# A change to a kernel

A Trainium2 kernel in raw Bass. Each change is traced through the code before it is run; then its result is given, and at the end why.

## The inputs

From the reference program:

~~~python
kernel_name = 'mk_gnn_resnorm_d4_gnn_r64_7ea764'
~~~

The reference program's inputs, by name, type and shape:

~~~text
x: float32 [50000, 96]
src: int32 [25000]
dst: int32 [25000]
edge_attr_17: float32 [25000, 17]
L0_gnn_W1: float32 [96, 17]
L0_gnn_b1: float32 [96]
L0_gnn_W2: float32 [96, 96]
L0_gnn_b2: float32 [96]
L0_gnn_Ws: float32 [96, 96]
L0_gnn_bs: float32 [96]
L0_gnn_Wn: float32 [96, 96]
L0_gnn_bn: float32 [96]
L3_gnn_W1: float32 [96, 96]
L3_gnn_b1: float32 [96]
L3_gnn_W2: float32 [96, 96]
L3_gnn_b2: float32 [96]
L3_gnn_prelu_a: float32 [96]
~~~

## The kernel

This version passes the check below. Parts that the changes do not touch are left out, as marked.

~~~python
from contextlib import ExitStack
import concourse.bass as bass
import numpy as np
from concourse import mybir
fp32 = mybir.dt.float32
bf16 = mybir.dt.bfloat16
i32 = mybir.dt.int32
ALU = mybir.AluOpType
ACT = mybir.ActivationFunctionType
AXX = mybir.AxisListType.X
N, E, D, ED = 50000, 25000, 96, 17
P = 128
U = 4
NT = -(-E // P)
GE = P * U
NGP = NT // U
NI = NGP
GF = E // GE
REST = E - GF * GE
CH = NT // 2
PAD = 65000.0
BIG = 1 << 20
TR = P * NT
LO = 256
HP = 98
NODES = HP * 2 * LO
MAGIC = 12582912.0
MF = 8
F_IN, F_OUT, F_SSTART, F_PD, F_L1 = range(5)
R_KEY, R_COL, R_CE, R_L1, R_CR, R_IC, R_OWN = range(7)
RG = 7
RO = 3
RA, RB, RW, RM = 2, 3, 2, 4
LAG = 12
HALF, FIRST = 25, 2
RECORDS_AT, SUMS_AHEAD = NGP, 3
# ... lines 37 to 42 stand in the diff
LOTS = (2,) * 10 + (3,) * 5 + (3, 4, 3, 4)
LOT_SENT = {"smooth": tuple((p, 0) for p in range(1, 16)) + ((15, 49),) * 2, "conv1": ((0, 49),) * 2}
LOT_LOADED = {"smooth": tuple((p, 42) for p in range(15)) + ((15, 12), (15, 24)), "conv1": ((0, 8), (0, 20))}
AHEAD = 60
EPS = 1e-5
GD = U * D
NP_ = 125
NJ = N // NP_
ZROWS = LO
K1, K2 = 10, 16
BETA = 0.9
THETA = BETA ** K1 + 0.1 * sum(BETA ** i for i in range(K1))
KAP = 1.0 + 0.1 / THETA
ROOTS = {
    "x1": (1.0, EPS),
    "x2": (1.0 + EPS / KAP ** 2, (EPS / KAP) ** 2),
    "x3": (1.0 + EPS * (KAP ** 2 + EPS) / (2 * KAP) ** 2, EPS ** 3 / (2 * KAP) ** 2),
    "twice": (1.0 + EPS / 4, EPS ** 2 / 4),
}
def slots_of(flat):
    return flat.rearrange("(g p u) -> p g u", p=P, u=U)
def by_group(x):
    return x.rearrange("p (g u) -> p g u", u=U)
def rows_of(table, g):
    return table[g * GE:(g + 1) * GE, :].rearrange("(p u) d -> p (u d)", u=U)
class Signal:
    def __init__(self, sem, first):
        self.sem, self.at = sem, first
class Chain:
    def __init__(self, eng, sem):
        self.eng, self.sem, self.n = eng, sem, 0
    def __call__(self, instruction):
        self.n += 1
        instruction.then_inc(self.sem, 1)
        self.eng.wait_ge(self.sem, self.n)
class Tail:
# ... lines 79 to 152 left out
    def seen(self, eng, n, offset):
# ... lines 154 to 156 left out
        stepped = self.p.shared("pass_stepped")
# ... lines 158 to 162 left out
    def h1_before(self, n):
        return sum(self.slots(k) for k in range(n))
# ... lines 165 to 305 left out
class Program:
    def __init__(self, nc, ctx, ins, out):
        self.nc, self.ctx, self.i, self.out = nc, ctx, ins, out
        self.counters, self.fresh, self.locals = {}, [], []
        self.filled = [self.sem(f"group_filled{r}") for r in range(RG)]
        self.groups = 0
    def sem(self, name):
        return self.ctx.enter_context(self.nc.semaphore(name))
# ... lines 314 to 321 left out
    def shared(self, name, dma=False, pool_dma=False):
        if name not in self.counters:
            self.counters[name] = Signal(self.sem(name), 0 if pool_dma else 16 if dma else 1)
            if not pool_dma:
                self.fresh.append(self.counters[name])
        return self.counters[name]
# ... lines 328 to 331 left out
    def fills(self, q):
        return self.filled[(self.groups + q) % RG]
    def full(self, q):
        return 16 * U * ((self.groups + q) // RG + 1)
    def dram(self, name, shape, dt=fp32):
        return self.nc.dram_tensor(name, shape, dt).ap()
    def build(self):
# ... lines 339 to 401 left out
        self.lot_in, self.lot_out = ([self.sem(f"lot_{n}{k}") for k in range(2)] for n in ("in", "out"))
# ... lines 403 to 522 left out
                pe.wait_ge(identity, 2)
                pe.wait_ge(cast, 1)
                for c in range(2):
                    nc.tensor.transpose(self.bank[c][0:CH, 0:P], self.src_f[:, c * CH:(c + 1) * CH],
                                        self.ident[:, :]).then_inc(turned, 1)
    def histograms(self):
        nc, i = self.nc, self.i
        T = self.T
        SK, JOIN, R8 = 3, 25, 2 * U
        with ExitStack() as s:
            def tmp(name, shape, dt=fp32):
                return s.enter_context(nc.sbuf_tensor(name, shape, dt))
            dig_i = tmp("dig_i", [P, NT], i32)
            dig_t = tmp("dig_t", [P, NT], i32)
            hi, lo = [tmp(f"hi{k}", [P, NT]) for k in range(2)], [self.lo_s, tmp("lo_d", [P, NT])]
            iota_hi = tmp("iota_hi", [P, 2 * HP], bf16)
            iota_lo = tmp("iota_lo", [P, LO], bf16)
            zeros = tmp("zeros", [P, 2 * LO], bf16)
            oh = [[tmp(f"oh{k}{u}", [P, 2 * HP], bf16) for u in range(R8)] for k in range(2)]
            ol = [[tmp(f"ol{k}{u}", [P, LO], bf16) for u in range(R8)] for k in range(2)]
            snap = [tmp(f"snap{u}", [HP, 4 * LO], bf16) for u in range(SK)]
            hist = [self.bank[0][0:HP, :], self.bank[1][0:HP, :]]
            const, zeroed, chain, digit, onehot, counted, rounded, split, joined = (
                self.local(f"hist_{n}") for n in ("const", "zeroed", "chain", "digit", "onehot", "counted", "rounded",
                                                  "split", "joined"))
            kept = [self.local(f"hist_kept{k}") for k in range(SK)]
            block = s.enter_context(nc.Block())
            @block.gpsimd
            def _(pool):
                self.start(pool)
                nc.gpsimd.iota(iota_hi[:, :], pattern=[[1, 2], [2, HP]], base=0, channel_multiplier=0,
                               allow_small_or_imprecise_dtypes=True).then_inc(const, 1)
                nc.gpsimd.iota(iota_lo[:, :], pattern=[[1, LO]], base=0, channel_multiplier=0,
# ... lines 556 to 563 stand in the diff
                            in_offset=bass.IndirectOffsetOnAxis(ap=self.src_i[:, t:t + 1], axis=0),
                        ).then_inc(self.fills(g), 16)
            @block.sync
            def _(sp):
                for g in range(NGP):
                    sp.wait_ge(split, g + 1)
                    sp.dma_start(self.snaps[g], snap[g % SK][:, :]).then_inc(kept[g % SK], 16)
                    if g % 2 == 0:
                        some = slice(g // 2 * (N // JOIN), (g // 2 + 1) * (N // JOIN))
                        sp.dma_start(self.both_t[some, 0:D], i["x"][some, :]).then_inc(joined, 16)
                for k in range(SK):
                    sp.wait_ge(kept[k], 16 * len(range(k, NGP, SK)))
                sp.wait_ge(joined, 16 * JOIN)
            @block.vector
            def _(dve):
                v = nc.vector
                link = Chain(dve, chain)
                def onehots(g):
                    if g >= 2:
                        dve.wait_ge(counted, g - 1)
                    for t in range(g * U, (g + 1) * U):
                        for k in (1, 0):
                            v.tensor_scalar(oh[k][t % R8][:, :], iota_hi[:, :], hi[k][:, t:t + 1], None, ALU.is_equal)
                            last = v.tensor_scalar(ol[k][t % R8][:, :], iota_lo[:, :], lo[k][:, t:t + 1], None,
                                                   ALU.is_equal)
                        last.then_inc(onehot, 1)
                def remainder(g):
                    dve.wait_ge(rounded, g + 1)
                    v.tensor_tensor(out=snap[g % SK][:, 2 * LO:4 * LO], in0=hist[0], in1=snap[g % SK][:, 0:2 * LO],
                                    op=ALU.subtract).then_inc(split, 1)
                for k, key in enumerate((self.src_f, self.key_d)):
                    link(v.tensor_copy(dig_i[:, :], key[:, :]))
# ... lines 596 to 632 left out
    def rank_edges(self):
# ... lines 634 to 638 left out
        with ExitStack() as s:
# ... lines 640 to 662 left out
            stat, mv = tmp("row_stat", [NP_, U * 6]), [tmp(f"row_mv{k}", [NP_, U * 2]) for k in range(SK)]
            sc, of = ([tmp(f"row_{n}{k}", [NP_, 2 * U]) for k in range(SK)] for n in ("scale", "shift"))
            const, chain, ohts, looked, nears, fars, met = (
                self.local(f"rank_{n}") for n in ("const", "chain", "ohts", "looked", "nears", "fars", "met"))
            rows_in_ = [self.local(f"rank_rows{b}") for b in range(2)]
            snapped = [self.local(f"rank_snapped{k}") for k in range(RN)]
            R = {n: self.local(f"row_{n}") for n in (
                "ones", "turned", "copied", "product", "added", "stats", "rooted", "scaled", "normed")}
            G = {n: self.local(f"edge_{n}") for n in ("turned", "copied", "hidden", "rect", "product", "gated")}
            el = [self.local(f"edge_landed{k}") for k in range(RE)]
            xl = [self.local(f"row_landed{k}") for k in range(XR)]
            astored = [self.local(f"row_stored{k}") for k in range(XA)]
            bstored = [self.local(f"row_last{k}") for k in range(XR)]
            xrows = i["x"].rearrange("(p j) d -> p (j d)", p=NP_)
            x1rows = self.x1t[TR:TR + N, :].rearrange("(p j) d -> p (j d)", p=NP_)
            x3rows = self.x3d.rearrange("(p j) d -> p (j d)", p=NP_)
            LAST = max(JN, 2 * NI) + 6
            messages = self.groups - NGP
            block = s.enter_context(nc.Block())
            @block.gpsimd
            def _(pool):
                nc.gpsimd.iota(iota_lo[:, :], pattern=[[1, LO]], base=0, channel_multiplier=0,
                               allow_small_or_imprecise_dtypes=True).then_inc(const, 1)
                nc.gpsimd.iota(iota_p[:, :], pattern=[[1, 2]], base=0, channel_multiplier=2,
                               allow_small_or_imprecise_dtypes=True).then_inc(const, 1)
                nc.gpsimd.memset(earlier[:, :], 1.0).then_inc(const, 1)
                pool.wait_ge(const, 3)
                nc.gpsimd.affine_select(out=earlier[:, GE - P:GE], in_=earlier[:, GE - P:GE], compare_op=ALU.is_gt,
                                        fill=0.0, base=0, pattern=[[-1, P]], channel_multiplier=1).then_inc(const, 1)
                for k, (index, of_, into, groups) in enumerate((
                        (self.src_i, self.meta, self.ms, NGP), (self.dst_i, self.both_t, rows_in, BOTH_FIRST))):
                    if k:
# ... lines 695 to 702 stand in the diff
                                in_offset=bass.IndirectOffsetOnAxis(ap=index[:, t:t + 1], axis=0),
                            ).then_inc(self.fills(q), 16)
            @block.sync
            def _(sp):
                def load(n):
                    b, rows = n % 2, slice(n * U, (n + 1) * U)
                    sp.dma_start(hb[:, b, :], self.hrow[rows, :].rearrange("t q -> (t q)").partition_broadcast(HP)
                                 ).then_inc(rows_in_[b], 16)
                    sp.dma_start(sbr[:, b, :], self.srow[rows, :].rearrange("t q -> (t q)").partition_broadcast(P)
                                 ).then_inc(rows_in_[b], 16)
                def load_snap(n):
                    if n >= RN:
                        sp.wait_ge(looked, (n - RN + 1) * U)
                    sp.dma_start(snap[n % RN][:, :], self.snaps[n]).then_inc(snapped[n % RN], 16)
                def load_edge(n):
                    if n >= RE:
                        sp.wait_ge(G["turned"], n - RE + 1)
                    rows = min(GE, E - n * GE) // U
                    sp.dma_start(ea[n % RE][0:rows, :],
                                 i["ea"][n * GE:n * GE + rows * U, :].rearrange("(p u) c -> p (u c)", u=U)
                                 ).then_inc(el[n % RE], 16)
                def load_x(n):
                    if n >= XR:
                        sp.wait_ge(bstored[n % XR], 16 * (n // XR))
                    sp.dma_start(X[n % XR], xrows[:, n * GD:(n + 1) * GD]).then_inc(xl[n % XR], 16)
                def store_rows(m):
                    sp.wait_ge(R["normed"], m + 1)
                    sp.dma_start(x1rows[:, m * GD:(m + 1) * GD], A[m % XA]).then_inc(astored[m % XA], 16)
                    sp.dma_start(x3rows[:, m * GD:(m + 1) * GD], X[m % XR]).then_inc(bstored[m % XR], 16)
                load(0)
                load_snap(0)
                load_edge(0)
# ... lines 735 to 757 left out
            def _(dve):
# ... lines 759 to 812 left out
                def gate(n):
                    dve.wait_ge(G["product"], n + 1)
                    dve.wait_ge(self.filled[(messages + n) % RG], 16 * U * ((messages + n) // RG + 1))
# ... lines 816 to 970 left out
    def node_records(self):
        nc = self.nc
        with ExitStack() as s:
            def tmp(name, shape, dt=fp32):
                return s.enter_context(nc.sbuf_tensor(name, shape, dt))
            M = 2 * LO
            deg = [tmp(f"deg{k}", [HP, M]) for k in range(2)]
            cum, end, place, mask = (tmp(n, [HP, M]) for n in ("cum", "end", "place", "mask"))
# ... lines 979 to 1002 left out
            def _(dve):
# ... lines 1004 to 1006 left out
                for k in range(2):
# ... lines 1008 to 1013 left out
                    link(nc.vector.tensor_scalar(end[:, :], cum[:, :], off[:, 0:1], -1.0, ALU.add, ALU.add))
                    link(nc.vector.tensor_single_scalar(mask[:, :], deg[k][:, :], 0.5, op=ALU.is_gt))
                    if k == 0:
                        link(nc.vector.scalar_tensor_tensor(out=place[:, :], in0=end[:, :], scalar=float(ZROWS),
# ... lines 1018 to 1020 left out
                    else:
                        link(nc.vector.tensor_mul(record[:, :, F_PD], end[:, :], mask[:, :]))
                    link(nc.vector.tensor_copy(record[:, :, (F_OUT, F_IN)[k]], deg[k][:, :]))
                    if k == 0:
                        link(nc.vector.scalar_tensor_tensor(out=record[:, :, F_SSTART], in0=end[:, :], scalar=1.0,
# ... lines 1026 to 1033 left out
    def prepare(self):
# ... lines 1035 to 1037 left out
        with ExitStack() as s:
# ... lines 1039 to 1044 left out
            blank = tmp("blank_record", [TR + U - E, MF])
            xt = [tmp(f"prep_xt{k}", [D + 2, GE]) for k in range(2)]
            at_ = [tmp(f"prep_at{k}", [D, GE]) for k in range(2)]
            MR = 3
            masks = [tmp(f"prep_mask{k}", [D, GE], bf16) for k in range(MR)]
            stat = tmp("prep_stat", [P, U * 6])
            mv = tmp("prep_mv", [P, U * 2])
            mean = [tmp(f"prep_mean{k}", [P, U]) for k in range(2)]
            sc, of = ([tmp(f"prep_{n}{k}", [P, 2 * U]) for k in range(2)] for n in ("scale", "shift"))
            S = {n: self.local(f"prep_{n}") for n in (
                "blanked", "made", "inner", "const", "roots", "rooted", "scanned", "stepped", "acopied", "aadded",
                "astats", "arooted", "ascaled", "anormed", "astored", "blank_stored")}
            masked = [self.local(f"prep_masked{k}") for k in range(MR)]
            cont = tmp("cont_s", [P, NT], bf16)
            none = tmp("none_s", [1, 1], bf16)
            seg = tmp("seg_c", [P, NT]), tmp("seg_e", [P, NT])
            got, after = ms, record
            key = got[:, :, R_KEY]
            got_in, linked = self.local("order_landed"), self.local("order_linked")
            def cols(x, g):
                return x[:, g * GD:(g + 1) * GD]
            def own(g):
                return rows_in[:, g * U:(g + 1) * U, 0:D]
            def by_row(x):
                return x.rearrange("p (u d) -> p u d", d=D)
            def scattered(eng):
                for q in range(3 * NGP - RG, 3 * NGP):
                    eng.wait_ge(self.fills(q), self.full(q))
            stage = s.enter_context(ExitStack())
            block = stage.enter_context(nc.Block())
            @block.gpsimd
            def _(pool):
# ... lines 1077 to 1083 stand in the diff
                            in_offset=bass.IndirectOffsetOnAxis(ap=self.dst_i[:, t:t + 1], axis=0),
                        ).then_inc(self.fills(q), 16)
                pool.wait_ge(S["blank_stored"], 16)
                for g in range(NGP):
# ... lines 1088 to 1094 stand in the diff
                            out=self.rec[0:TR, :], out_offset=bass.IndirectOffsetOnAxis(ap=row[:, t:t + 1], axis=0),
                            in_=record[:, t, :], in_offset=None, bounds_check=TR - 1,
                            oob_is_err=False).then_inc(self.fills(q), 16)
                scattered(pool)
            @block.sync
            def _(sp):
                sp.wait_ge(S["blanked"], 1)
                sp.dma_start(self.rec[E:TR + U, :], blank[:, :]).then_inc(S["blank_stored"], 16)
                def load_mask(g):
                    if g >= MR:
                        sp.wait_ge(S["scanned"], g - MR + 1)
                    sp.dma_start(masks[g % MR][:, :], self.mask_d[g * GE:(g + 1) * GE].partition_broadcast(D)
                                 ).then_inc(masked[g % MR], 16)
                def order_in():
                    scattered(sp)
                    for to, k in ((got, 0), (after, 1)):
                        sp.dma_start(to[:, :, :].rearrange("p (g u) f -> p g (u f)", u=U),
                                     self.rec[k:k + TR, :].rearrange("(g p u) f -> p g (u f)", p=P, u=U)).then_inc(got_in, 16)
                def order_out():
                    sp.wait_ge(linked, 1)
                    with nc.allow_non_contiguous_dma(reason="four numbers of each partition"):
                        sp.dma_start(slots_of(self.mask_s[1:TR + 1]), by_group(cont[:, :])).then_inc(self.order_masked, 16)
                with nc.allow_non_contiguous_dma(reason="one number"):
                    sp.dma_start(self.mask_s[0:1].rearrange("(p u) -> p u", p=1), none[:, :]).then_inc(self.order_masked, 16)
                for g in range(NGP + 5):
                    if g < NGP:
                        load_mask(g)
                    if g == RECORDS_AT:
                        order_in()
                    if g == RECORDS_AT + 4:
                        order_out()
                    m = g - 5
                    if 0 <= m < NGP:
                        sp.wait_ge(S["anormed"], m + 1)
                        sp.dma_start(rows_of(self.x1t, m), cols(T, m)).then_inc(S["astored"], 16)
                        sp.dma_start(by_row(rows_of(self.tab2, m)), own(m)).then_inc(S["astored"], 16)
                sp.wait_ge(S["astored"], 32 * NGP)
            @block.tensor
            def _(pe):
# ... lines 1134 to 1140 left out
                def turn_own(g):
                    q = NGP + g
                    pe.wait_ge(self.fills(q), self.full(q))
# ... lines 1144 to 1168 left out
            def _(act):
                a_ = nc.scalar
                def root(n, r, second, spread, done):
# ... lines 1172 to 1175 left out
                    a_.activation(sc[k][0:r, U:2 * U], var, ACT.Sqrt, bias=self.eps[second][0:r, :],
                                  scale=ROOTS[second][0]).then_inc(done, 1)
# ... lines 1178 to 1205 left out
            def _(dve):
# ... lines 1207 to 1232 left out
                def sums(g):
                    dve.wait_ge(S["stepped"], g + 3)
                    x = cols(T, g)
                    link(v.scalar_tensor_tensor(out=by_row(x), in0=by_row(self.bank[4 + g % 2][:, 0:GD]), scalar=0.0,
                                                in1=own(g), op0=ALU.max, op1=ALU.add))
# ... lines 1238 to 1254 left out
                for g in range(NGP + 3):
                    if g in (0, FIRST):
                        part = g // FIRST
                        landed = NGP + (NGP if part else HALF)
                        for q in range(landed - RG, landed):
                            dve.wait_ge(self.fills(q), self.full(q))
# ... lines 1261 to 1279 left out
            done, self.locals = self.locals, []
            @block.gpsimd
            def _(pool):
                for handle in done:
# ... lines 1284 to 1297 left out
        self.locals = done
# ... lines 1299 to 1335 left out
        link(v.tensor_tensor(out=self.own2[:, h], in0=a, in1=md[:, h, F_PD], op=ALU.add))
        link(v.tensor_copy(record[:, h, R_KEY], self.src_f[:, h]))
        link(v.tensor_copy(record[:, h, R_COL], md[:, h, F_PD]))
        link(v.tensor_copy(record[:, h, R_L1], md[:, h, F_L1]))
        dve.wait_ge(S["rooted"], part + 1)
        link(v.reciprocal(self.dinv_e[:, h], ra))
        link(v.reciprocal(self.dinv_d[:, h], rb))
        link(v.tensor_single_scalar(self.root_d[:, h], rb, 1.0 / 9.0, op=ALU.mult))
        link(v.tensor_tensor(out=self.both[:, h], in0=self.dinv_d[:, h], in1=self.root_d[:, h], op=ALU.add))
        link(v.tensor_copy(record[:, h, R_IC], rc))
        link(v.reciprocal(re, re))
        link(v.tensor_single_scalar(record[:, h, R_CR], re, BETA, op=ALU.mult))
        link(v.reciprocal(rd, rd))
        link(v.tensor_copy(record[:, h, R_CE], rd))
    def passes(self, name, mode):
        nc, i = self.nc, self.i
        K = {"power": K1, "smooth": K2}.get(mode, 1)
        power, smooth, conv = mode == "power", mode == "smooth", mode in ("conv1", "conv2")
        out_rows = mode == "conv2"
        looped = not conv
        tables = {"power": self.tab1, "smooth": self.tab2}.get(mode)
        table_at = 2 * TR if smooth else ZROWS
        first = {"power": self.x1t[:, :], "smooth": self.tab2[0:2 * TR, :], "conv1": self.x3t, "conv2": self.h1t}[mode]
        index0 = {"power": self.col_i, "smooth": self.first_i}.get(mode, self.l3)
        later = self.l1 if power else self.l2
        segments = self.mask_s if power else self.mask_d
        before = {"power": self.col_c, "smooth": self.dinv_e}[mode] if looped else None
        names = ("scaled", "stepped", "scanned", "summed", "made", "ready", "kept", "inner", "stats", "rooted",
                 "inverted", "normed", "copied", "active")
        sig = {n: self.shared(f"pass_{n}") for n in names}
        (scaled, stepped, scanned, summed, made, ready, kept, inner, stats, rooted, inverted, normed, copied,
         active) = (sig[n] for n in names)
# ... lines 1368 to 1374 stand in the diff
        final = K - 1
        steps_of = NGP + (5 if conv else 1)
        late = 1 if conv else 0
        def back_at(g):
            return g + 2 if g + 2 < NGP else g + 1
        def backs(g):
            return [j for j in range(max(0, g - 2), min(g, NGP)) if back_at(j) == g]
        def updated(g):
            return [j for j in range(max(0, g - 3), min(g, NGP)) if back_at(j) + 1 == g]
        def step(eng, p, g):
            eng.wait_ge(stepped.sem, stepped.at + p * steps_of + g + 1)
        def step_back(eng, q):
            step(eng, q // NGP, back_at(q % NGP))
        def group(x, g):
            return x[:, g * GD:(g + 1) * GD]
        def a_bank(q):
            return self.bank[q % RA]
        def b_bank(q):
            return self.bank[RA + q % RB]
        def tile(b, t):
            return b[:, t % U * D:(t % U + 1) * D]
        def stores_before(r, n):
            return len(range(r, n, RO))
        with ExitStack() as s:
            def tmp(n, shape, dt=fp32):
                return s.enter_context(nc.sbuf_tensor(f"{name}_{n}", shape, dt))
            G = [tmp(f"g{r}", [P, GD]) for r in range(RG)]
            O = [tmp(f"o{r}", [P, GD]) for r in range(RO)]
            W = [tmp(f"w{r}", [D, GE]) for r in range(RW)]
            masks = [tmp(f"m{r}", [D, GE], bf16) for r in range(RM)]
# ... lines 1405 to 1411 stand in the diff
                zones, weight = self.sem(f"{name}_ones"), self.v1 if mode == "conv1" else self.v2
            if not conv or out_rows:
                stat, mv = tmp("stat", [P, U * 6]), [tmp(f"mv{k}", [P, U * 2]) for k in range(2)]
                s1, o1, s2, o2 = ([tmp(f"{n}{k}", [P, U]) for k in range(SR)] for n in ("s1", "o1", "s2", "o2"))
            tails = self.tails if looped else None
            lots_before = len(LOT_SENT["smooth"]) if conv else 0
            lots_sent, lots_loaded = LOT_SENT.get(mode, ()), LOT_LOADED.get(mode, ())
            block = s.enter_context(nc.Block())
# ... lines 1420 to 1425 stand in the diff
                if q >= RO:
                    r = q % RO
# ... lines 1428 to 1438 stand in the diff
                return 16 * U * sum(LOTS[k % 2:k:2])
            def send_lots(pool, at):
                for n, when in enumerate(lots_sent):
                    if when == at:
                        send_lot(pool, lots_before + n)
            def send_lot(pool, k):
                a, b = lot_groups(k)
                lot = self.lots[k % 2]
                pool.wait_ge(self.lot_in[k % 2], 16 * (k // 2 + 1))
                for t in range(a * U, b * U):
                    nc.gpsimd.indirect_dma_start(
                        out=self.out, out_offset=bass.IndirectOffsetOnAxis(ap=self.tgt_s[:, t:t + 1], axis=0),
                        in_=lot[:, (t - a * U) * D:(t - a * U + 1) * D], in_offset=None,
                        bounds_check=N - 1, oob_is_err=False).then_inc(self.lot_out[k % 2], 16)
            @block.gpsimd
            def _(pool):
# ... lines 1455 to 1462 stand in the diff
                                in_offset=bass.IndirectOffsetOnAxis(ap=self.own2[:, t:t + 1], axis=0),
                            ).then_inc(self.fills(g), 16)
                for p in range(K):
                    index = later[(p + 1) % 2] if p else index0
# ... lines 1467 to 1476 stand in the diff
                    for g in range(NGP):
                        q = p * NGP + g
                        if q >= RG:
# ... lines 1480 to 1485 stand in the diff
                                in_=tables[0:table_at + (2 - p % 2) * TR, :] if p else first,
                                in_offset=bass.IndirectOffsetOnAxis(ap=index[:, t:t + 1], axis=0),
                            ).then_inc(self.fills(own + q), 16)
                        if out_rows and g >= LAG:
                            send(pool, g - LAG)
                send_lots(pool, (final, NGP))
# ... lines 1492 to 1498 stand in the diff
            def _(pe):
                def turn(q):
                    if before is not None and q < NGP:
                        pe.wait_ge(scaled.sem, scaled.at + q + 1)
                    else:
                        landed(pe, q)
                    if q >= RA and not backs(q % NGP):
                        pe.wait_ge(scanned.sem, scanned.at + q - RA + 1)
                    for u in range(U):
                        last = nc.tensor.transpose(a_bank(q)[0:D, u:GE:U], G[q % RG][:, u * D:(u + 1) * D], self.ident[:, :])
                    return last
                def turn_back(q):
                    pe.wait_ge(scanned.sem, scanned.at + q + 1)
                    if q >= RB:
                        if power:
                            pe.wait_ge(made.sem, made.at + q - RB + 1)
                        else:
                            pe.wait_ge(summed.sem, summed.at + q - RB + 1)
                    for u in range(U):
                        last = nc.tensor.transpose(b_bank(q)[:, u * D:(u + 1) * D], W[q % RW][:, u:GE:U],
                                                   self.ident[0:D, 0:D])
                    return last
                def turn_sums(g):
                    pe.wait_ge(kept.sem, kept.at + g + 1)
                    if g:
                        pe.wait_ge(copied.sem, copied.at + g)
                    for u in range(U):
                        last = nc.tensor.transpose(self.bank[5][0:D, u * P:(u + 1) * P], Z[g % 2][:, u * D:(u + 1) * D],
                                                   self.ident[:, :])
                    return last
                def mult(g):
                    pe.wait_ge(copied.sem, copied.at + g + 1)
# ... lines 1531 to 1552 left out
            def _(act):
                a = nc.scalar
                def prepare(g):
                    landed(act, g)
                    for t in range(g * U, (g + 1) * U):
                        last = a.activation(tile(G[g % RG], t), tile(G[g % RG], t), ACT.Copy, scale=before[:, t:t + 1])
                    last.then_inc(scaled.sem, 1)
                def weigh(g):
# ... lines 1561 to 1563 left out
                    for t in range(g * U, (g + 1) * U):
                        to, of = (tile(Z[g % 2], t),) * 2 if conv else (tile(group(T, g), t), tile(O[q % RO], t))
# ... lines 1566 to 1588 left out
                def normal(g):
                    act.wait_ge(inverted.sem, inverted.at + g + 1)
                    x, y = group(T, g), group(XS, g)
                    for u in range(U):
                        c = slice(u * D, (u + 1) * D)
                        if not out_rows:
# ... lines 1595 to 1599 left out
                for p in range(K):
                    for g in range(NGP + (1 if looped and p < final else 7 + late)):
# ... lines 1602 to 1607 left out
                        if (looped or out_rows) and 0 <= g - 5 - late < NGP:
                            root(g - 5 - late)
                        if (looped or out_rows) and 0 <= g - 7 - late < NGP:
# ... lines 1611 to 1619 left out
            def _(dve):
# ... lines 1621 to 1634 left out
                def sum_up(p, g):
# ... lines 1636 to 1647 left out
                    if RO <= q:
                        dve.wait_ge(ready.sem, ready.at + min(q - RO + 1, updates))
                    o = O[q % RO][:, :]
                    if p == final:
                        if g >= RO:
                            dve.wait_ge(kept.sem, kept.at + g - RO + 1)
                        link(v.scalar_tensor_tensor(out=o, in0=group(XS, g), scalar=10.0, in1=b, op0=ALU.mult, op1=ALU.add))
                        v.tensor_tensor(out=o, in0=o, in1=group(T, g), op=ALU.add).then_inc(summed.sem, 1)
                        return
                    v.tensor_tensor(out=o, in0=b, in1=group(T, g), op=ALU.add).then_inc(summed.sem, 1)
                def pass_on(p, g):
                    q = p * NGP + g
                    at = slice(g * U, (g + 1) * U)
                    o = O[q % RO][:, :].rearrange("p (u d) -> p u d", d=D)
                    if power:
                        if back_at(g) == NGP:
                            step_back(dve, q)
                        free(dve, q)
                        if q >= RO:
                            dve.wait_ge(ready.sem, ready.at + q - RO + 1)
                        of, by = b_bank(q)[:, 0:GD].rearrange("p (u d) -> p u d", d=D), self.lcoef if p == final else self.coef_s
                    else:
                        dve.wait_ge(summed.sem, summed.at + q + 1)
                        of, by = o, self.coef_d
                    v.tensor_tensor(out=o, in0=of, in1=by[:, at].unsqueeze(2).to_broadcast([P, U, D]), op=ALU.mult
                                    ).then_inc(made.sem, 1)
                def update(p, g):
                    q = p * NGP + g
                    there, o = group(T, g), O[q % RO][:, :]
                    dve.wait_ge(made.sem, made.at + q + 1)
                    if smooth:
                        v.tensor_tensor(out=there, in0=o, in1=group(XS, g), op=ALU.add).then_inc(ready.sem, 1)
                    elif p == 0:
                        v.tensor_copy(there, o).then_inc(ready.sem, 1)
                    else:
                        dve.wait_ge(ready.sem, ready.at + q - NGP + 1)
                        if p != final - 1:
# ... lines 1685 to 1691 stand in the diff
                        link(v.tensor_tensor(out=cube, in0=cube, in1=by, op=ALU.mult))
                        link(v.scalar_tensor_tensor(out=there, in0=group(XS, g), scalar=KAP, in1=there, op0=ALU.mult,
                                                    op1=ALU.add))
                        dve.sem_inc(ready.sem, 1)
                def spread(g):
                    x, mvg = group(T, g), mv[g % 2]
                    if g:
                        dve.wait_ge(stats.sem, stats.at + g)
                    if g >= 2:
                        dve.wait_ge(rooted.sem, rooted.at + g - 1)
                        dve.wait_ge(inverted.sem, inverted.at + g - 1)
                    for u in range(U):
                        last = v.bn_stats(out=stat[:, u * 6:(u + 1) * 6], in_=x[:, u * D:(u + 1) * D])
                    link(last)
                    for u in range(U):
                        last = v.bn_aggr(out=mvg[:, u * 2:(u + 1) * 2], in_=stat[:, u * 6:(u + 1) * 6])
                    last.then_inc(stats.sem, 1)
                def invert(g):
                    dve.wait_ge(rooted.sem, rooted.at + g + 1)
                    dve.wait_ge(stats.sem, stats.at + g + 1)
                    if g >= SR:
                        dve.wait_ge(normed.sem, normed.at + g - SR + 1)
                    k = g % SR
                    sc, of, sd, od = (x_[k][:, :] for x_ in (s1, o1, s2, o2))
                    mu = mv[g % 2][:, :].rearrange("p (u c) -> p u c", c=2)[:, :, 0]
                    def shift(to, by):
                        return v.scalar_tensor_tensor(out=to, in0=mu, scalar=-1.0, in1=by, op0=ALU.mult, op1=ALU.mult)
                    if power:
                        v.reciprocal(sd, sd)
                    link(v.reciprocal(sc, sc))
                    if smooth:
                        link(v.tensor_tensor(out=sd, in0=sc, in1=self.dinv_d[:, g * U:(g + 1) * U], op=ALU.mult))
                    last = shift(of, sc)
                    if not out_rows:
                        last = shift(od, sd)
                    last.then_inc(inverted.sem, 1)
                def activate(g):
                    step(dve, 0, g + 5)
                    if g >= 2 and not out_rows:
# ... lines 1731 to 1739 left out
                    if out_rows:
# ... lines 1741 to 1745 left out
                if smooth:
                    for g in range(NGP):
                        dve.wait_ge(self.fills(g), self.full(g))
# ... lines 1749 to 1754 left out
                for p in range(K):
# ... lines 1756 to 1769 left out
                    for g in range(NGP + 7 + late):
# ... lines 1771 to 1779 left out
                        if (looped or out_rows) and 0 <= g - 6 - late < NGP:
# ... lines 1781 to 1784 left out
                        if (looped or out_rows) and 0 <= g - 4 - late < NGP:
# ... lines 1786 to 1792 left out
            def _(sp):
# ... lines 1794 to 1800 left out
                def load_lot(k):
                    a, b = lot_groups(k)
                    if k >= 2:
                        sp.wait_ge(self.lot_out[k % 2], lots_out(k))
# ... lines 1805 to 1818 left out
                for p in range(K):
                    at = table_at + p % 2 * TR
                    for g in range(NGP + (1 if p < final else 8 + late)):
# ... lines 1822 to 1827 left out
                        if p < final:
                            for n in backs(g):
                                q = p * NGP + n
                                sp.wait_ge(made.sem, made.at + q + 1)
                                sp.dma_start(rows_of(tables[at:at + TR, :], n), O[q % RO][:, :]
                                             ).then_inc(stored[q % RO].sem, 16)
# ... lines 1834 to 1839 left out
                for r in range(RO):
                    if looped:
                        sp.wait_ge(stored[r].sem, stored[r].at + 16 * stores_before(r, updates))
        self.groups += own + K * NGP
# ... lines 1844 to 1851 left out
        for x in (stats, rooted, inverted):
            x.at += NGP * (looped or out_rows)
# ... lines 1854 to 1856 left out
        for r in range(RO):
# ... lines 1858 to 1885 left out
~~~

## The check

Each version is built for the chip and then run in the instruction-level simulator with its race detector on. The run must end, and the outputs must be finite and agree with the reference within bounds. A version can fail by a data race, a semaphore race, a deadlock, NaN or inf, wrong values, a read of memory that it has not written, or a refusal by the build. The simulator fills memory that was never written with NaN and refuses most reads of bytes that still belong to an earlier tile.

## Change 1, to the kernel above

~~~diff
--- before.py
+++ after.py
@@ -37,6 +37,7 @@
 PERIOD = 6
 SLOTS = 40
 OWN = 25
+AHEAD_GROUPS = 2
 BOTH_FIRST = 39
 SR = 3
 LOT_ROOM = (4, 3)
@@ -556,8 +557,8 @@
                                allow_small_or_imprecise_dtypes=True).then_inc(const, 1)
                 nc.gpsimd.memset(zeros[:, :], 0.0).then_inc(const, 1)
                 for g in range(NGP):
-                    if g >= RG:
-                        pool.wait_ge(self.fills(g), self.full(g - RG))
+                    if g >= AHEAD_GROUPS:
+                        pool.wait_ge(self.fills(g - AHEAD_GROUPS), self.full(g - AHEAD_GROUPS))
                     for t in range(g * U, (g + 1) * U):
                         nc.gpsimd.indirect_dma_start(
                             out=T[:, t * D:(t + 1) * D], out_offset=None, in_=i["x"],
@@ -695,8 +696,8 @@
                         pool.wait_ge(met, 16)
                     for g in range(groups):
                         q = k * NGP + g
-                        if q >= RG:
-                            pool.wait_ge(self.fills(q), self.full(q - RG))
+                        if q >= AHEAD_GROUPS:
+                            pool.wait_ge(self.fills(q - AHEAD_GROUPS), self.full(q - AHEAD_GROUPS))
                         for t in range(g * U, (g + 1) * U):
                             nc.gpsimd.indirect_dma_start(
                                 out=into[:, t, :], out_offset=None, in_=of_,
@@ -1077,7 +1078,7 @@
                 self.start(pool)
                 for g in range(BOTH_FIRST, NGP):
                     q = NGP + g
-                    pool.wait_ge(self.fills(q), self.full(q - RG))
+                    pool.wait_ge(self.fills(q - AHEAD_GROUPS), self.full(q - AHEAD_GROUPS))
                     for t in range(g * U, (g + 1) * U):
                         nc.gpsimd.indirect_dma_start(
                             out=rows_in[:, t, :], out_offset=None, in_=self.both_t,
@@ -1088,7 +1089,7 @@
                     q = 2 * NGP + g
                     if g in (0, HALF):
                         pool.wait_ge(S["made"], 1 + g // HALF)
-                    pool.wait_ge(self.fills(q), self.full(q - RG))
+                    pool.wait_ge(self.fills(q - AHEAD_GROUPS), self.full(q - AHEAD_GROUPS))
                     pool.wait_ge(S["stepped"], min(g + SUMS_AHEAD, NGP))
                     for t in range(g * U, (g + 1) * U):
                         nc.gpsimd.indirect_dma_start(
@@ -1368,7 +1369,7 @@
         stored = [self.shared(f"pass_stored{r}", True) for r in range(RO)]
         masked = [self.shared(f"pass_masked{r}", True) for r in range(RM)]
         ended = self.shared("pass_ended", True)
-        sent = self.shared("pass_sent", pool_dma=True)
+        sent = [self.sem(f"rows_sent{r}") for r in range(RO)] if out_rows else []
         T, XS = self.T, self.XS
         updates = (K - 1) * NGP
         own = NGP * smooth
@@ -1405,7 +1406,7 @@
             if smooth:
                 split = self.sem("own_split")
             if power:
-                own_landed = self.sem("own_landed")
+                own_landed = [self.sem(f"own_landed{r}") for r in range(RO)]
             if conv:
                 Z, zt, H = ([tmp(f"{n}{k}", sh) for k in range(2)] for n, sh in (("z", [P, GD]), ("zt", [D + 1, GE]),
                                                                                ("h", [P, GD])))
@@ -1420,6 +1421,10 @@
             def background(kind, eng, p, g):
                 if tails and 1 <= g <= SLOTS and p < final:
                     tails.turn(kind, eng, (p + (K1 - 1) * smooth) * SLOTS + g - 1)
+            def own_chunk(t):
+                return t // OWN * -(-OWN // U) + t % OWN // U
+            def own_count(k, end):
+                return 16 * sum(own_chunk(t) < end and own_chunk(t) % RO == k % RO for t in range(NT))
             def landed(eng, q):
                 eng.wait_ge(self.fills(own + q), self.full(own + q))
             def free(eng, q):
@@ -1428,11 +1433,14 @@
                     eng.wait_ge(stored[r].sem, stored[r].at + 16 * stores_before(r, min(q, updates)))
             def send(pool, g):
                 pool.wait_ge(normed.sem, normed.at + g + 1)
+                back = 1 if g < NGP - LAG else AHEAD_GROUPS
+                if g >= back:
+                    pool.wait_ge(sent[(g - back) % RO], 16 * U * len(range((g - back) % RO, g - back + 1, RO)))
                 for t in range(g * U, (g + 1) * U):
                     nc.gpsimd.indirect_dma_start(
                         out=self.out, out_offset=bass.IndirectOffsetOnAxis(ap=self.tgt_d[:, t:t + 1], axis=0),
                         in_=T[:, t * D:(t + 1) * D], in_offset=None, bounds_check=N - 1, oob_is_err=False,
-                    ).then_inc(sent.sem, 16)
+                    ).then_inc(sent[g % RO], 16)
             def lot_groups(k):
                 return sum(LOTS[:k]), sum(LOTS[:k + 1])
             def lots_out(k):
@@ -1455,8 +1463,8 @@
                 self.start(pool)
                 if smooth:
                     for g in range(NGP):
-                        if g >= RG:
-                            pool.wait_ge(self.fills(g), self.full(g - RG))
+                        if g >= AHEAD_GROUPS:
+                            pool.wait_ge(self.fills(g - AHEAD_GROUPS), self.full(g - AHEAD_GROUPS))
                         for t in range(g * U, (g + 1) * U):
                             nc.gpsimd.indirect_dma_start(
                                 out=T[:, t * D:(t + 1) * D], out_offset=None, in_=first,
@@ -1467,10 +1475,14 @@
                     if p:
                         if power:
                             for t in range((p - 1) * OWN, min(p * OWN, NT)):
+                                n = own_chunk(t)
+                                if n >= AHEAD_GROUPS and own_chunk(t - 1) != n:
+                                    k = n - AHEAD_GROUPS
+                                    pool.wait_ge(own_landed[k % RO], own_count(k, k + 1))
                                 nc.gpsimd.indirect_dma_start(
                                     out=XS[:, t * D:(t + 1) * D], out_offset=None, in_=self.x1t,
                                     in_offset=bass.IndirectOffsetOnAxis(ap=self.own1[:, t:t + 1], axis=0),
-                                ).then_inc(own_landed, 16)
+                                ).then_inc(own_landed[own_chunk(t) % RO], 16)
                         send_lots(pool, (p, 0))
                         for r in range(RO):
                             pool.wait_ge(stored[r].sem, stored[r].at + 16 * stores_before(r, p * NGP))
@@ -1480,6 +1492,9 @@
                             step(pool, (q - RG) // NGP, (q - RG) % NGP)
                         elif smooth:
                             pool.wait_ge(self.fills(own + q), self.full(own + q - RG))
+                        back = 1 if out_rows and g > LAG else AHEAD_GROUPS
+                        if q >= back:
+                            pool.wait_ge(self.fills(own + q - back), self.full(own + q - back))
                         for t in range(g * U, (g + 1) * U):
                             nc.gpsimd.indirect_dma_start(
                                 out=tile(G[q % RG], t), out_offset=None,
@@ -1492,7 +1507,8 @@
                 if out_rows:
                     for g in range(NGP - LAG, NGP):
                         send(pool, g)
-                    pool.wait_ge(sent.sem, sent.at + 16 * NT)
+                    for r in range(RO):
+                        pool.wait_ge(sent[r], 16 * U * len(range(r, NGP, RO)))
                     for k in range(2):
                         pool.wait_ge(self.lot_out[k], 16 * U * sum(LOTS[k::2]))
             @block.tensor
@@ -1685,7 +1701,8 @@
                             v.tensor_tensor(out=there, in0=there, in1=o, op=ALU.add).then_inc(ready.sem, 1)
                             return
                         if g == 0:
-                            dve.wait_ge(own_landed, 16 * NT)
+                            for r in range(RO):
+                                dve.wait_ge(own_landed[r], own_count(r, own_chunk(NT - 1) + 1))
                         by = self.icoef[:, g * U:(g + 1) * U].unsqueeze(2).to_broadcast([P, U, D])
                         cube = there.rearrange("p (u d) -> p u d", d=D)
                         link(v.tensor_tensor(out=there, in0=there, in1=o, op=ALU.add))
~~~

### Trace

1. The hunks in order.
 - A constant `AHEAD_GROUPS = 2` is added.
 - Histogram gathers into `T`: the wait on group g-7 becomes a wait on group g-2, on the `group_filled` semaphores.
 - Rank gathers into `ms` and `rows_in`: the same swap, with q = g or 49+g.
 - Prepare gathers (g from 39) and the record scatters: the same swap.
 - `sent`: one shared signal becomes three semaphores `rows_sent{r}`, made only for conv2.
 - `own_landed`: one semaphore becomes three. `own_chunk` and `own_count` are new.
 - `send`: a new wait, and it increments `sent[g % RO]`.
 - Smooth's own gathers: the g-2 swap.
 - The power loop over `own1` gains a wait at each chunk start.
 - The main gather loop gains a wait `back` groups behind.
 - The final waits on `sent` and DVE's wait on `own_landed` become loops.

2. Histogram. NT=196, NGP=49, RG=7, and each group adds 4·16=64 to one semaphore. Does dropping the g-7 wait let two groups be in flight on one semaphore? At g=2 Pool waits for group 0 on semaphore 0 at 64. At g=7, which uses semaphore 0 again, group 0 was already waited at g=2. At g=9 the wait is for group 7, semaphore 0 at 128, and both groups on it are counted. At g=48 it waits for group 46. The next increment on the semaphore of g-2 comes at g+5, which is not yet issued. Each value is therefore the sum of all that was issued on it, which is what the Trainium skill's DMA page requires when it says only the full count means landed. The g-7 wait is contained in the one made five trips earlier.

3. Rank. q=0 and q=1 have no wait; the former code had none for q=0..6. q=2 waits `full(0)`, whose value includes the earlier phase's groups on that semaphore through `self.groups`, so all increments are needed. At the start Pool's group waits have not covered histogram groups 47 and 48, against seven before. Can q=5, on the semaphore of group 47 if groups stands at 49, mix with it? The former code ordered that no better: it issued q=5 with no wait at all. The line that advances `groups` is left out. The q=7 wait names semaphore 5 with the sum of both. For k=1, q=49 waits for 47 and the last, q=87, for 85. Nothing becomes less ordered here.

4. Prepare. q=88 (g=39) waits for 86, which rank issued as g=37; the `groups` base must be the same, and it already was, since the former line waited for q=81 there. q=98 waits for 96, g=47 of the same block. The last, q=146, waits for 144. DVE's wait over `range(landed - RG, landed)` for 67..73: can q=74 feed the semaphore of q=67 early? q=74 is issued after 72 has been waited for, and 67 was waited for at issue of 69. It cannot. `scattered` waits for 140..146, the totals of all seven.

5. Could any of these stop for ever? Each waits for DMAs already issued by Pool itself, whose own conditions were met before issue. No engine's progress is needed to finish them, so no cycle forms. The same holds for Pool's waits in the later hunks.

6. Smooth. Own groups 0..48 as in step 2. The main loop at q=0 has no back wait, but `elif smooth` keeps `full(own + q - RG)`: own group 42 at q=0, 47 at q=5, 48 at q=6. Back waits begin at q=2 with `fills(49+0)`. Its value counts own group 42 too, already landed. At q=7 `step` takes over for buffer reuse, and the back wait for q=5 is extra. Power at q=2 waits for q=0; prepare's last groups were all drained by `scattered`. The buffer guard on `G[q % RG]` is still the unchanged `step`.

7. Power's own rows. `t // OWN * -(-OWN // U)` is t//25 times 7. Chunks for t=0..24 are 0..6, chunk 6 holding one tile. Pass 1: at t=8, n=2, t-1 gives 1, so it waits for chunk 0: `own_landed[0]` at 64. At t=24, n=6 waits for chunk 4 on semaphore 1: chunks 1 and 4, 128. Pass 2: t=25, n=7, `own_chunk(24)`=6, waits for chunk 5 on semaphore 2: chunks 2 and 5, 128. At t=49, n=13 waits for chunk 11: chunks 2, 5, 8, 11 at 256. Do uneven chunks spoil the count? At n=8 the wait is for chunk 6 on semaphore 0: chunks 0, 3, 6 give 9 tiles, 144, and `own_count` counts exactly those tiles. Chunk n shares a semaphore with n-3, which was waited for at n-1. So each value stands for one set of increments.

8. The end: pass 8 covers t=175..195, and pass 9 has an empty range since 200 > 196. The last chunk is 49+20//4=54. DVE waits with end 55, so r=0,1,2 together make 196·16, each the full total of its semaphore. It runs at p=8, g=0, before the first read of `XS` in the cube branch. Pool issues them before pass 8's gathers, so DVE can be served.

9. `send` in conv2. NGP-LAG=37. g=0: back=1 and no wait. g=1: `sent[0]` at 64·len(range(0,1,3))=64. g=6: `sent[2]`, range(2,6,3) has 2 and 5, 128. g=36 waits for 35. g=37: back=2 waits for 35 again, so 36 and 37 are open on semaphores 0 and 1. g=38 uses semaphore 2, where 35 is done. g=39 uses semaphore 0 after waiting for 37; was 36 done? Yes, g=38 waited for 36. At g=48 it waits for 46. The final waits: 17, 16 and 16 groups, 49 in all, the old 196 tiles. The source rows keep the `normed` wait.

10. The conv2 gather: q=g, so g=12 uses back 2, g=13 onward uses back 1: g=13 waits for 12. Exact, since group 12 is the newest on its semaphore.

11. Names. `sent` is now a list; printed uses are all changed. Lines 1844-1851, 1854-1856 and 1858-1885, where a `.at` might be stepped, are left out and marked untouched. `sent` no longer needs a base because conv2 is the only `out_rows` mode. `own_landed` is only read under power branches. The two lists are new semaphores from zero, with net four more; the total cannot be formed from the printed lines. `n`, `k`, `back` and `r` are locals that clash with nothing printed.

12. Weighing. The change only adds throttling, and every replaced wait is implied by a stronger one. The riskiest new access is the read of `XS` after the split count, closed by `own_count(r, own_chunk(NT - 1) + 1)`, the full total per semaphore. Residual risk lies in the semaphore total and unseen uses of `sent`. The forecast is a pass.

Verdict before the run: it passes the check (chance of passing: 91 in 100).

### Result

The version passed the check. It also gave the right result on a Trainium2 chip.

## Why change 1 passed

A near version failed with a semaphore race:

~~~text
SemaphoreRace: Pool (I-18844) waits for semaphore $249 own_landed >= 16, which can be met by Pool (I-18820) (incremented it to 16) and also by Pool (I-18841) (incremented it to 128): on hardware the wait may pass after either.
~~~

From that version to this one (the hunks that bear on the fault; 4 others are left out):

~~~diff
--- before.py
+++ after.py
@@ -1407,5 +1407,5 @@
                 split = self.sem("own_split")
             if power:
-                own_landed = self.sem("own_landed")
+                own_landed = [self.sem(f"own_landed{r}") for r in range(RO)]
             if conv:
                 Z, zt, H = ([tmp(f"{n}{k}", sh) for k in range(2)] for n, sh in (("z", [P, GD]), ("zt", [D + 1, GE]),
@@ -1422,4 +1422,8 @@
                 if tails and 1 <= g <= SLOTS and p < final:
                     tails.turn(kind, eng, (p + (K1 - 1) * smooth) * SLOTS + g - 1)
+            def own_chunk(t):
+                return t // OWN * -(-OWN // U) + t % OWN // U
+            def own_count(k, end):
+                return 16 * sum(own_chunk(t) < end and own_chunk(t) % RO == k % RO for t in range(NT))
             def landed(eng, q):
                 eng.wait_ge(self.fills(own + q), self.full(own + q))
@@ -1475,10 +1476,12 @@
                         if power:
                             for t in range((p - 1) * OWN, min(p * OWN, NT)):
-                                if t >= AHEAD_GROUPS * U:
-                                    pool.wait_ge(own_landed, 16 * (t - AHEAD_GROUPS * U + 1))
+                                n = own_chunk(t)
+                                if n >= AHEAD_GROUPS and own_chunk(t - 1) != n:
+                                    k = n - AHEAD_GROUPS
+                                    pool.wait_ge(own_landed[k % RO], own_count(k, k + 1))
                                 nc.gpsimd.indirect_dma_start(
                                     out=XS[:, t * D:(t + 1) * D], out_offset=None, in_=self.x1t,
                                     in_offset=bass.IndirectOffsetOnAxis(ap=self.own1[:, t:t + 1], axis=0),
-                                ).then_inc(own_landed, 16)
+                                ).then_inc(own_landed[own_chunk(t) % RO], 16)
                         send_lots(pool, (p, 0))
                         for r in range(RO):
@@ -1698,5 +1702,6 @@
                             return
                         if g == 0:
-                            dve.wait_ge(own_landed, 16 * NT)
+                            for r in range(RO):
+                                dve.wait_ge(own_landed[r], own_count(r, own_chunk(NT - 1) + 1))
                         by = self.icoef[:, g * U:(g + 1) * U].unsqueeze(2).to_broadcast([P, U, D])
                         cube = there.rearrange("p (u d) -> p u d", d=D)
~~~

The place most likely to break is the new throttle on the `XS` gathers. Pool keeps about two chunks in flight and waits only for the older one.

In the near version all of them incremented one `own_landed`. At t=8 eight DMAs are out, worth 128, and the wait asks for 16·(8-8+1)=16. That is the message's `own_landed >= 16`, met by the increment to 16 and also by the one to 128. The DMA page of the Trainium skill gives the ground. Each DMA's 16 engines post their +1 independently, so early completions of later DMAs can fill the count for an unfinished one.

Here `.then_inc(own_landed[own_chunk(t) % RO], 16)` puts neighbouring chunks on different semaphores. `pool.wait_ge(own_landed[k % RO], own_count(k, k + 1))` asks for everything yet issued on that one. At t=8 it is 64 on semaphore 0, while chunk 1 counts on semaphore 1. Chunk 3 returns to semaphore 0 only at t=12, after chunk 1 was waited for. The one-tile chunk 6 gives 9 tiles, 144, at n=8. DVE then waits for all three totals, 196 tiles.

The rule comes from the message and the skill page: a wait is ambiguous when its semaphore is also incremented by a DMA that the wait does not count and that is ordered neither after the wait nor after the increments it counts.

The trace in hindsight. The forecast was right. Step 7 decided it: it showed that each waited value equals everything issued on its semaphore, the uneven chunk 6 included. Steps 2 and 9 did the same for `group_filled` and for the split `sent`, with 17, 16 and 16 groups in the final waits.

Step 3 left the advance of `groups` to unprinted lines. Step 11 could not form the semaphore total and could not tell whether the left-out lines use `sent`. The passing build and run settle both doubts for this version. The trace named no fault.

To carry over. When a throttle makes a queue wait for an older DMA while newer ones are in flight, check that the newer ones increment another semaphore, so that the waited value is the full total issued on its own, unless they are ordered after the increments that the wait counts. Where chunks are uneven, recount that total at the short chunk.
